# A change to a kernel

A Trainium2 kernel in raw Bass. Each change is traced through the code before it is run; then its result is given, and at the end why.

## The inputs

From the reference program:

~~~python
kernel_name = 'mk_seq_preln_d1_jaxref_r4_237fb2'
~~~

The reference program's inputs, by name, type and shape:

~~~text
L0_attn_x: float32 [4, 1024, 256]
L0_attn_wq: float32 [256, 1024]
L0_attn_wk_down: float32 [256, 64]
L0_attn_wv_down: float32 [256, 64]
L0_attn_wk_up: float32 [32, 128]
L0_attn_wv_up: float32 [32, 128]
L0_attn_wo: float32 [1024, 256]
L0_ffn_attn_mask: bool [1024, 1024]
L0_ffn_Wg: float32 [256, 16]
L0_ffn_Wq: float32 [16, 256, 64]
L0_ffn_bq: float32 [16, 64]
L0_ffn_Wkv: float32 [16, 256, 128]
L0_ffn_bkv: float32 [16, 128]
L0_ffn_Wo: float32 [16, 64, 256]
L0_ffn_bo: float32 [256]
L0_ffn_ln_g: float32 [256]
L0_ffn_ln_b: float32 [256]
~~~

## The kernel

This version passes the check below. Parts that the changes do not touch are left out, as marked.

~~~python
from contextlib import ExitStack
import concourse.bass as bass
from concourse import mybir
B, T, D = 4, 1024, 256
NH, NKV, DH, DL = 8, 2, 128, 32
HG = NH // NKV
P = 128
TT = T // P
CH = 512
NC = T // CH
CT = CH // P
ND = D // P
KS = 3 * DL
KM = KS + 2
EPS = 1e-5
SCALE = DH ** -0.5
MASKED = -(2.0 ** 126)
TILES = [(c, kt) for c in range(NC) for kt in range(CT * (c + 1))]
NE = len(TILES)
def first_query(c, kt):
    return max(0, kt - CT * c) * P
def st_units():
    out = []
    for e, (c, kt) in enumerate(TILES):
        per = max(1, CH // (CH - first_query(c, kt)))
        per = 4 if per >= 4 else per
        out += [(e, h, per) for h in range(0, HG, per)]
    return out
ST = st_units()
NST = len(ST)
ST_END = [1 + max(n for n, u in enumerate(ST) if u[0] == e) for e in range(NE)]
def mx_units():
    out = []
    for t in range(TT):
        w = (t % CT + 1) * P
        per = HG if HG * w <= 2 * CH else 2
        out += [(t, h, per, 1, w) for h in range(0, HG, per)]
        if t >= CT:
            out += [(t, h, 2, 0, CH) for h in range(0, HG, 2)]
    return out
MX = mx_units()
NMX = len(MX)
MX_C0 = sum(u[0] < CT for u in MX)
MX_AT = [1, 2, 2, 2, 1, 1, 2, 2, 2, 1, 3, 1]
MX_FROM = [sum(MX_AT[:e]) for e in range(NE)]
assert sum(MX_AT) == NMX and NMX % 2 == 0 and NST % 2 == 0 and NE == 12
USES_START = ["wqT0", "wqT1", "wqT2", "wqT3", "upT", "wq", "xT0", "xT1", "k0", "qa0", "xT2", "xT3",
              "k1", "qa1", "wo", "v", "qb0", "qb1", "m0"]
SETUP = USES_START.index("xT0")
FIRST, MID, LAST = 0, 1, 2
WINDOW0 = [[], ["m1", "sum1"], ["xT0", "sT1"], ["xT1", "rT1"], ["xT2", "f2"], ["f3", "xT3"], ["m0", "sum0"],
           ["k0", "sT0"], ["qa0", "rT0"], ["k1"], ["qa1"], []]
WINDOW1 = [[], ["m1", "sum1"], ["sT1"], ["rT1", "qb0"], ["qb1"], ["v"], ["m0", "sum0"],
           ["sT0"], ["rT0"], ["f0"], ["f1"], []]
def without(window, *names):
    return [[u for u in uses if u not in names] for uses in window]
USES_AT = {
    FIRST: [without(WINDOW0, "sum1", "sT1", "rT1", "f2", "f3"), WINDOW1],
    MID: [WINDOW0, WINDOW1],
    LAST: [without(WINDOW0, "xT0", "xT1", "xT2", "xT3", "k0", "k1", "qa0", "qa1"),
           without(WINDOW1, "qb0", "qb1", "v", "m0")],
}
USES_END = ["sum1", "sT1", "rT1", "f2", "f3"]
NORM1_AT = [(e, part) for e in range(4) for part in (0, 2)]
ADD_AT = {9: 6, 11: 8}
APPLY_AT = [8, 11]
def program(nc, x_d, wq_d, wkd_d, wvd_d, wku_d, wvu_d, wo_d, lng_d, lnb_d, out_d):
    F, R, BF = mybir.dt.float32, mybir.dt.float32r, mybir.dt.bfloat16
    ACT, ALU, AX = mybir.ActivationFunctionType, mybir.AluOpType, mybir.AxisListType
    with ExitStack() as ctx:
        def sb(name, shape, dtype=F):
            return ctx.enter_context(nc.sbuf_tensor(name, shape, dtype))
        def ps(name, shape, dtype=F):
            return ctx.enter_context(nc.psum_tensor(name, shape, dtype))
        def sem(name):
            return ctx.enter_context(nc.semaphore(name))
        ident = sb("ident", [P, P])
        identb = sb("identb", [P, P], BF)
        maskb = sb("maskb", [P, P], BF)
        ones = sb("ones", [P, DL])
        minus_half = sb("minus_half", [P, B * TT])
        lng = sb("lng", [P, D])
        lnb = sb("lnb", [P, D])
        wqk = sb("wqk", [P, ND, NH * DL])
        wkd = sb("wkd", [P, ND, NKV * DL])
        wvd = sb("wvd", [P, ND, NKV * DL])
        wvo = sb("wvo", [P, NKV, D])
        upT = sb("upT", [P, 2, DL])
        up = sb("up", [DL, 2, DH])
        x = sb("x", [P, B, TT, D])
        xn = sb("xn", [P, TT, D])
        xnT = sb("xnT", [P, ND, T])
        q_hi = sb("q_hi", [P, T], R)
# ... lines 94 to 137 left out
        start_read = [sem(f"start_read{i}") for i in range(4)]
        sh_read = sem("sh_read")
        hi_ready = sem("hi_ready")
        mx_full = sem("mx_full")
        mx_free = sem("mx_free")
        mx_step = sem("mx_step")
        max_ready = sem("max_ready")
        rows_in = sem("rows_in")
        st_full = sem("st_full")
        exp_done = sem("exp_done")
        diag_done = sem("diag_done")
        pair_done = sem("pair_done")
        pv_done = sem("pv_done")
        u_read = sem("u_read")
        wide_ready = sem("wide_ready")
        u_ready = sem("u_ready")
        v_ready = sem("v_ready")
        qstack_in = [[sem(f"qstack_in{g}{c}") for c in range(NC)] for g in range(NKV)]
        kstack_in = [[sem(f"kstack_in{g}{c}") for c in range(NC)] for g in range(NKV)]
        quad_done = sem("quad_done")
        ln_step = sem("ln_step")
        var_ready = sem("var_ready")
        rstd_ready = sem("rstd_ready")
        xn_ready = sem("xn_ready")
        x1_ready = sem("x1_ready")
        x1b_ready = sem("x1b_ready")
        y_ready = sem("y_ready")
        out_done = sem("out_done")
        carrier = sem("carrier")
        def flat(table):
            return [name for e in range(NE) for name in table[e]]
        def wait_apart(eng, *waits):
            for s, v in waits:
                eng.wait_ge(s, v)
                eng.sem_inc(carrier, 1)
        PV_AHEAD, PAIRS_AHEAD, U_AHEAD, Y_AHEAD = 3, 2, 1, 1
        def pv_count(w, tiles):
            return w * NE + (PV_AHEAD + tiles)
        def pair_count(w, pairs):
            return w * (NE // 2) + (PAIRS_AHEAD + pairs)
        def u_count(w, chunks):
            return w * NC + (U_AHEAD + chunks)
        def y_count(b, chunks):
            return b * NC + (Y_AHEAD + chunks)
        def uses_of(kind):
            return sum(len(flat(USES_AT[kind][g])) for g in range(NKV))
        def uses_before(b):
            if isinstance(b, int) and b == 0:
                return 0
            return (b - 1) * uses_of(MID) + uses_of(FIRST)
        def start_bank(name):
            return start_ps[USES_START.index(name) % len(start_ps)]
        def start_sem(name):
            return start_read[USES_START.index(name) % len(start_ps)]
        def start_full(name):
            return USES_START.index(name) + 1
        def wait_start(eng, name):
            eng.wait_ge(start_sem(name), USES_START.index(name) // len(start_ps) + 1)
        def sh_fills(n):
            return n + (len(USES_START) + 1)
        def use_no(b, g, kind, name):
            before = len(flat(USES_AT[kind][0])) if g else 0
            return uses_before(b) + (before + flat(USES_AT[kind][g]).index(name))
        USES_ALL = uses_before(B - 1) + uses_of(LAST)
        def sum0_before(b, g, kind):
            if g:
                return use_no(b, 0, kind, "sum0")
            names = flat(USES_AT[MID][1])
            return uses_before(b) - (len(names) - names.index("sum0"))
        block = ctx.enter_context(nc.Block())
        @block.sync
        def _(sp):
# ... lines 210 to 216 left out
            for b in range(1, B):
                sp.dma_start(x[:, b, :, :], x_d[b].rearrange("(t p) d -> p t d", p=P)).then_inc(x_in, 16)
            sp.dma_start(lng[:, :], lng_d[None, :].to_broadcast([P, D])).then_inc(ln_in, 16)
            sp.dma_start(lnb[:, :], lnb_d[None, :].to_broadcast([P, D])).then_inc(ln_in, 16)
            def stack_q(g, c):
                s = slice(c * CH, (c + 1) * CH)
                for piece, src in enumerate((q_hi, q_hi, q_lo)):
                    sp.dma_start(qs[g][piece * DL:(piece + 1) * DL, c, :, :].bitcast(F), src[:, s].bitcast(F)
                                 ).then_inc(qstack_in[g][c], 16)
            def stack_k(g, c):
                s = slice(c * CH, (c + 1) * CH)
                for piece, src in enumerate((k_hi, k_lo, k_hi)):
                    sp.dma_start(ks[g][piece * DL:(piece + 1) * DL, s].bitcast(F),
                                 src[g * DL:(g + 1) * DL, s].bitcast(F)).then_inc(kstack_in[g][c], 16)
            wait_start(sp, "k0")
            stack_k(0, 0)
            wait_start(sp, "qa0")
            stack_q(0, 0)
            wait_start(sp, "k1")
            stack_k(0, 1)
            wait_start(sp, "qa1")
            stack_q(0, 1)
            stack_k(1, 0)
            stack_k(1, 1)
            wait_start(sp, "qb0")
            stack_q(1, 0)
            wait_start(sp, "qb1")
            stack_q(1, 1)
            def batch(b, kind):
                w = b * 2
                if kind != FIRST:
                    put(b - 1, 1)
                wait_apart(sp, (st_full, w * NST + ST_END[7]),
                           (sh_read, use_no(b, 0, kind, "k0") + 1))
                stack_k(0, 0)
                wait_apart(sp, (sh_read, use_no(b, 0, kind, "qa0") + 1))
                stack_q(0, 0)
                wait_apart(sp, (st_full, w * NST + NST),
                           (sh_read, use_no(b, 0, kind, "k1") + 1))
                stack_k(0, 1)
                wait_apart(sp, (sh_read, use_no(b, 0, kind, "qa1") + 1))
                stack_q(0, 1)
                wait_apart(sp, (st_full, w * NST + (NST + ST_END[3])),
                           (sh_read, use_no(b, 1, kind, "qb0") + 1))
                stack_q(1, 0)
                wait_apart(sp, (st_full, w * NST + (NST + ST_END[7])))
                stack_k(1, 0)
                put(b, 0)
                wait_apart(sp, (st_full, w * NST + 2 * NST))
                stack_k(1, 1)
                wait_apart(sp, (sh_read, use_no(b, 1, kind, "qb1") + 1))
                stack_q(1, 1)
            def put(b, c):
                wait_apart(sp, (y_ready, y_count(b, c + 1)))
                sp.dma_start(out_d.rearrange("b (c t p) d -> b c p t d", c=NC, p=P)[b, c], y[:, :, :]
                             ).then_inc(out_done, 16)
            batch(0, FIRST)
            with sp.Fori(1, B - 1) as b:
                batch(b, MID)
            put(B - 2, 1)
            put(B - 1, 0)
            put(B - 1, 1)
            sp.wait_ge(out_done, 16 * y_count(B, 0))
        @block.tensor
        def _(pe):
            def shared(n):
                if isinstance(n, int) and n == 0:
                    wait_start(pe, USES_START[(len(USES_START) - 1) // 4 * 4])
                else:
                    pe.wait_ge(sh_read, n)
            def starting(name):
                i = USES_START.index(name)
                if i >= len(start_ps):
                    wait_start(pe, USES_START[i - len(start_ps)])
            def st(w, g, n):
                e, h0, nh = ST[n]
                c, kt = TILES[e]
                off = first_query(c, kt)
                width = CH - off
                if n == 0 or ST[n - 1][0] != e:
                    if kt == 0:
                        pe.wait_ge(rows_in, w * 64 + 32 * (c + 1))
                if not (isinstance(w, int) and w == 0 and n < 2):
                    pe.wait_ge(exp_done, w * NST + (n - 1))
                nc.tensor.matmul(st_ps[n % 2][:, 0:nh * width], ks[g][0:KM, kt * P:(kt + 1) * P],
                                 qs[g][0:KM, c, h0:h0 + nh, off:CH], start=True, stop=True).then_inc(st_full, 1)
            def mx(w, bb, g, n):
                t, h0, nh, own, width = MX[n]
                if n == 0:
                    pe.wait_ge(qstack_in[g][0], (bb + 1) * 16 * 3)
                    pe.wait_ge(kstack_in[g][0], (bb + 1) * 16 * 3)
                if n == MX_C0:
                    pe.wait_ge(qstack_in[g][1], (bb + 1) * 16 * 3)
                    pe.wait_ge(kstack_in[g][1], (bb + 1) * 16 * 3)
                if not (isinstance(w, int) and w == 0 and n < 2):
                    pe.wait_ge(mx_free, w * NMX + (n - 1))
                pitch = 2 * CH // nh if width * nh > CH else width
                k0 = (t // CT) * CH if own else 0
                bank = mx_ps[n % 2]
                for i in range(nh):
                    last = nc.tensor.matmul(bank[:, i * pitch:i * pitch + width],
                                            qs[g][0:KS, t // CT, h0 + i, t % CT * P:(t % CT + 1) * P],
                                            ks[g][0:KS, k0:k0 + width], start=True, stop=not own)
                    if own:
                        last = nc.tensor.matmul(bank[:, i * pitch + width - P:i * pitch + width],
                                                identb[:, :], maskb[:, :], start=False, stop=True)
                last.then_inc(mx_full, 1)
            def pv(w, g, e):
                c, kt = TILES[e]
                off = first_query(c, kt)
                slot = e // 2 if e % 2 == 0 else 6 + (e // 2) % 2
                if e == 0:
                    pe.wait_ge(v_ready, w + 1)
                if kt == 0 and not (isinstance(w, int) and w == 0 and c == 0):
                    pe.wait_ge(u_read, u_count(w, c))
                if kt >= CT * c:
                    pe.wait_ge(diag_done, w * TT + (kt + 1))
                else:
                    pe.wait_ge(exp_done, w * NST + ST_END[e])
                for h in range(HG):
                    last = nc.tensor.matmul(u_ps[h * DL:(h + 1) * DL, off:CH], v[g][:, kt, :],
                                            pr[:, slot, h, off:CH], start=kt == 0, stop=kt == CT * (c + 1) - 1)
                last.then_inc(pv_done, 1)
            def sums(w, c):
                pairs = [e for e in range(0, NE, 2) if TILES[e][0] == c]
                if c:
                    pairs = [pairs[0], pairs[-1]]
                    pe.wait_ge(quad_done, w + 1)
                for e in pairs:
                    off = first_query(*TILES[e])
                    pe.wait_ge(pair_done, pair_count(w, e // 2 + 1))
                    for h in range(HG):
                        last = nc.tensor.matmul(sh_ps[h * DL:(h + 1) * DL, off:CH], ones[:, :],
                                                pr[:, e // 2, h, off:CH], start=e == pairs[0], stop=e == pairs[-1])
                return last
            def fill(name, n, w, wn, nb):
                bank = sh_ps
                if n is None:
# ... lines 355 to 360 left out
                if kind == "xT":
                    pe.wait_ge(xn_ready, nb * TT + (1 if n is None else 2 * c - 5))
                    for i in range(2):
                        for d in range(ND):
# ... lines 365 to 388 left out
                elif kind == "m":
                    pe.wait_ge(max_ready, wn * NC + 1 if c == 0 else w * NC + 2)
                    last = nc.tensor.transpose(bank[0:2 * HG * CT, 0:P],
                                               mx_split[:, :, :, :].rearrange("p a h t -> p (a h t)").bitcast(F),
                                               ident[:, :])
                elif kind == "sum":
                    last = sums(w - c, c)
                elif kind == "sT":
                    for t in range(CT):
# ... lines 398 to 439 left out
            last.then_inc(sh_full, 1)
            for name in USES_START[SETUP:]:
                if name == "wo":
                    starting("wo")
                    pe.wait_ge(wo_loaded, 16)
                    for h in range(NH):
                        gg, j = h // HG, h % HG
                        last = nc.tensor.matmul(start_bank("wo")[j * DL:(j + 1) * DL, gg * D:(gg + 1) * D],
                                                upT[:, 1, :], wo_in[:, h, :], start=True, stop=True)
                    last.then_inc(sh_full, 1)
                    continue
                if name == "m0":
                    for i in range(MX_C0):
                        mx(0, 0, 0, i)
                fill(name, None, 0, 0, 0)
            for n in range(ST_END[0]):
                st(0, 0, n)
            for i in range(MX_C0, NMX):
                mx(0, 0, 0, i)
            def batch(b, kind):
                for g in range(NKV):
                    w = b * 2 + g
                    wn = b * 2 + (g + 1)
                    no_m = kind == LAST and g == 1
                    for e in range(NE):
                        units = list(range(ST_END[e - 1], ST_END[e])) if e else []
                        beside = [] if no_m else list(range(MX_FROM[e], MX_FROM[e] + MX_AT[e]))
                        names = list(USES_AT[kind][g][e])
                        for part in range(4):
                            if units:
                                st(w, g, units.pop(0))
                            if part == 1 and names:
                                name = names.pop(0)
                                fill(name, use_no(b, g, kind, name), w, wn, b + 1)
                            if part == 1 and e:
                                pv(w, g, e - 1)
                            if part != 1 and beside:
                                mx(wn, b + g, 1 - g, beside.pop(0))
                            if part == 3 and names:
                                name = names.pop(0)
                                fill(name, use_no(b, g, kind, name), w, wn, b + 1)
                    if not no_m:
                        for n in range(ST_END[0]):
                            st(wn, 1 - g, n)
                    pv(w, g, NE - 1)
            batch(0, FIRST)
            with pe.Fori(1, B - 1) as b:
                batch(b, MID)
            batch(B - 1, LAST)
            for i, name in enumerate(USES_END):
                fill(name, USES_ALL + i, 2 * B, 0, 0)
        @block.scalar
        def _(act):
            def exps(w, e, sum_before, between=None):
                c, kt = TILES[e]
                off = first_query(c, kt)
                width = CH - off
                slot = e // 2 if e % 2 == 0 else 6 + (e // 2) % 2
                first = isinstance(w, int) and w == 0
                if e % 2 == 0:
                    if not first:
                        act.wait_ge(sh_full, sh_fills(sum_before))
                elif not (first and e < 4):
                    act.wait_ge(pv_done, pv_count(w, e - 3))
                    act.wait_ge(pair_done, pair_count(w, e // 2 - 1))
                n0 = ST_END[e - 1] if e else 0
                for n in range(n0, ST_END[e]):
                    _, h0, nh = ST[n]
                    if n == n0 + 2 and between:
                        between()
                    act.wait_ge(st_full, w * NST + (n + 1))
                    nc.scalar.activation(pr[:, slot, h0:h0 + nh, off:CH],
                                         st_ps[n % 2][:, 0:nh * width].rearrange("p (h q) -> p h q", h=nh),
                                         ACT.Exp, scale=SCALE).then_inc(exp_done, 1)
            def copy_u(w, c):
                act.wait_ge(pv_done, pv_count(w, CT if c == 0 else NE))
                if not (isinstance(w, int) and w == 0 and c == 0):
                    act.wait_ge(u_ready, u_count(w, c))
                nc.scalar.activation(u_raw[:, :], u_ps[:, :], ACT.Copy).then_inc(u_read, 1)
            def read(name, n, w, g, nb):
                bank = sh_ps if n is not None else start_bank(name)
                done = sh_read if n is not None else start_sem(name)
                c = int(name[-1]) if name[-1].isdigit() else 0
                kind = name.rstrip("0123456789")
                if kind in ("sT", "rT", "f"):
                    return
                act.wait_ge(sh_full, start_full(name) if n is None else sh_fills(n))
                if kind == "xT":
                    dst = xnT[:, :, 2 * c * P:2 * (c + 1) * P].rearrange("p d (i q) -> p i d q", i=2)
                    nc.scalar.activation(dst, bank[:, :].rearrange("p (i d q) -> p i d q", i=2, d=ND), ACT.Copy
                                         ).then_inc(done, 1)
                elif kind == "k":
                    for gg in range(NKV):
                        if not (isinstance(nb, int) and nb == 0):
                            act.wait_ge(kstack_in[gg][c], nb * 16 * 3)
                    nc.scalar.activation(k_hi[:, c * CH:(c + 1) * CH], bank[0:NKV * DL, :], ACT.Copy
                                         ).then_inc(hi_ready, 1)
                elif kind in ("qa", "qb"):
                    if kind == "qb":
                        act.wait_ge(qstack_in[0][c], (nb + 1) * 16 * 3)
                    elif not (isinstance(nb, int) and nb == 0):
                        act.wait_ge(qstack_in[1][c], nb * 16 * 3)
                    nc.scalar.activation(q_hi[:, c * CH:(c + 1) * CH], bank[:, :], ACT.Copy
                                         ).then_inc(hi_ready, 1)
                elif kind == "sum":
                    nc.scalar.activation(s_raw[:, :], bank[:, :], ACT.Copy).then_inc(done, 1)
                elif kind == "v":
                    if not (isinstance(nb, int) and nb == 0):
                        act.wait_ge(v_ready, nb * 2)
                    nc.scalar.activation(v_both[:, :, :].rearrange("p t n -> p (t n)"), bank[:, :], ACT.Copy
                                         ).then_inc(done, 1)
                else:
                    wm, gm = (w + 1, 1 - g) if c == 0 else (w, g)
                    if not (isinstance(wm, int) and wm == 0 and c == 0):
                        act.wait_ge(rows_in, wm * 64 + 32 * c)
                    nc.scalar.activation(mx_row[:, :], bank[0:2 * HG * CT, 0:P], ACT.Copy).then_inc(done, 1)
                    if n is None:
                        wait_start(act, name)
                    else:
                        act.wait_ge(sh_read, n + 1)
                    for part in range(2):
                        act.dma_start(qs[gm][KS + part:KS + part + 1, c, :, :].rearrange("p h q -> p (h q)")
                                      .rearrange("p (r q) -> p r q", q=P).bitcast(F),
                                      mx_row[part * HG * CT:(part + 1) * HG * CT, :].bitcast(F)
                                      ).then_inc(rows_in, 16)
            def setup(name, dst, src):
                act.wait_ge(sh_full, start_full(name))
                nc.scalar.activation(dst, src, ACT.Copy).then_inc(start_sem(name), 1)
            for n in range(4):
                setup(f"wqT{n}", wqT[:, 2 * n:2 * n + 2, :].rearrange("p h n -> p (h n)"), start_bank(f"wqT{n}")[:, :])
            setup("upT", upT[:, :, :].rearrange("p a l -> p (a l)"), start_bank("upT")[:, 0:2 * DL])
            setup("wq", wqk[:, :, :].rearrange("p d (g l h) -> p (d g) h l", g=NKV, h=HG),
                  start_bank("wq")[:, :].rearrange("p (a h l) -> p a h l", h=HG, l=DL))
            for name in USES_START[SETUP:]:
                if name == "wo":
                    setup("wo", wvo[:, :, :].rearrange("p g n -> p (g n)"), start_bank("wo")[:, :])
                else:
                    read(name, None, -1, 1, 0)
            exps(0, 0, None)
            def batch(b, kind):
                for g in range(NKV):
                    w = b * 2 + g
                    no_before = kind == FIRST and g == 0
                    sums = [None if no_before else sum0_before(b, g, kind),
                            None if no_before else use_no(b, g, kind, "sum1")]
                    for e in range(NE):
                        names = list(USES_AT[kind][g][e])
                        def next_use():
                            if names:
                                name = names.pop(0)
                                read(name, use_no(b, g, kind, name), w, g, b + 1)
                        if e:
                            exps(w, e, sums[TILES[e][0]], next_use if ST_END[e] - ST_END[e - 1] > 2 else None)
                        if e == CT:
                            copy_u(w, 0)
                        next_use()
                        next_use()
                    if g == 0:
                        exps(b * 2 + 1, 0, use_no(b, 0, kind, "sum0"))
                    elif kind != LAST:
                        exps(b * 2 + 2, 0, use_no(b, 1, kind, "sum0"))
                    copy_u(w, 1)
            batch(0, FIRST)
            with act.Fori(1, B - 1) as b:
                batch(b, MID)
            batch(B - 1, LAST)
            read("sum1", USES_ALL, 0, 0, 0)
        @block.vector
        def _(dve):
            def maxima(w, n):
                t, h0, nh, own, width = MX[n]
                pitch = 2 * CH // nh if width * nh > CH else width
                dve.wait_ge(mx_full, w * NMX + (n + 1))
                nc.vector.tensor_reduce(mx_part[:, t // CT, own, h0:h0 + nh, t % CT],
                                        mx_ps[n % 2][:, 0:nh * pitch].rearrange("p (h k) -> p h k", h=nh)[:, :, 0:width],
                                        AX.X, ALU.max).then_inc(mx_free, 1)
            def split_max(w, c, uses_done):
                dve.wait_ge(mx_free, w * NMX + (NMX if c else MX_C0))
                if not (isinstance(uses_done, int) and uses_done == 0):
                    dve.wait_ge(sh_full, uses_done)
                m = mx_part[:, 0, 1, :, :]
                if c:
                    nc.vector.tensor_tensor(mx_all[:, :, :], mx_part[:, 1, 0, :, :], mx_part[:, 1, 1, :, :], ALU.max
                                            ).then_inc(mx_step, 1)
                    dve.wait_ge(mx_step, w * 3 + 2)
                    m = mx_all[:, :, :]
                nc.vector.tensor_scalar(mx_split[:, 0, :, :], m, -1.0, None, ALU.mult).then_inc(mx_step, 1)
                dve.wait_ge(mx_step, w * 3 + (3 if c else 1))
                nc.vector.scalar_tensor_tensor(out=mx_split[:, 1, :, :], in0=m, scalar=-1.0,
                                               in1=mx_split[:, 0, :, :].bitcast(F), op0=ALU.mult, op1=ALU.subtract
                                               ).then_inc(max_ready, 1)
            def norm1_stats(b0, b1, count):
# ... lines 632 to 640 left out
                dve.wait_ge(ln_step, 2 * count)
                nc.vector.tensor_scalar(var1[:, b0:b1, :], mv1[:, b0:b1, :, 1], EPS, None, ALU.add
                                        ).then_inc(var_ready, 1)
            def norm1_apply(bb, tiles):
                for t in tiles:
                    last = nc.vector.tensor_scalar(xn[:, t, :], x[:, bb, t, :], mv1[:, bb, t, 0:1],
                                                   rstd1[:, bb, t:t + 1], ALU.subtract, ALU.mult)
                last.then_inc(xn_ready, 1)
            def add_pair(w, e, h):
                if h == 0:
                    dve.wait_ge(pair_done, pair_count(w, e // 2 + 1))
                first = pr[:, CT // 2, h, :]
                last = nc.vector.tensor_tensor(first, first, pr[:, e // 2, h, :], ALU.add)
                if e == 8 and h == HG - 1:
                    last.then_inc(quad_done, 1)
            def reciprocals(n):
                dve.wait_ge(sh_full, sh_fills(n))
                nc.vector.reciprocal(r_q[:, :, :], sh_ps[:, :].rearrange("p (t h l) -> p t h l", t=CT, h=HG)[:, :, :, 0]
                                     ).then_inc(sh_read, 1)
                dve.wait_ge(sh_read, n + 1)
                nc.vector.tensor_copy(r_wide[:, :, :, :], r_q[:, :, :, None].to_broadcast([P, CT, HG, DL])
                                      ).then_inc(wide_ready, 1)
            def divide(w, g, c, n):
                dve.wait_ge(sh_full, sh_fills(n))
                dve.wait_ge(u_read, u_count(w, c + 1))
                nc.vector.tensor_tensor(uT[g][:, c * CH:(c + 1) * CH], sh_ps[:, :], u_raw[:, :], ALU.mult
                                        ).then_inc(sh_read, 1)
                dve.wait_ge(sh_read, n + 1)
                dve.sem_inc(u_ready, 1)
            def residual(b, j, n):
                dve.wait_ge(sh_full, sh_fills(n))
                two = x[:, b, 2 * j:2 * j + 2, :]
                nc.vector.tensor_tensor(two, sh_ps[:, :].rearrange("p (i d) -> p i d", i=2), two, ALU.add
                                        ).then_inc(sh_read, 1)
                wait_apart(dve, (sh_read, n + 1))
                for t in range(2 * j, 2 * j + 2):
                    last = nc.vector.bn_stats(st2[:, t % CT, :], x[:, b, t, :])
                if j % 2:
                    last.then_inc(ln_step, 1)
            def norm2_stats(steps):
                wait_apart(dve, (ln_step, steps + 1))
                for t in range(CT):
                    last = nc.vector.bn_aggr(mv2[:, t, :], st2[:, t, :])
                last.then_inc(ln_step, 1)
                dve.wait_ge(ln_step, steps + 2)
                nc.vector.tensor_scalar(var2[:, :], mv2[:, :, 1], 1.0 + EPS, EPS * EPS, ALU.mult, ALU.add
                                        ).then_inc(var_ready, 1)
            def norm2_apply(b, c, powers, steps, part):
                if part == 0:
                    dve.wait_ge(out_done, y_count(b, c) * 16)
                if part >= 2:
                    norm2_end(b, c, powers, steps, part)
                    return
                for t in range(2 * part, 2 * part + 2):
                    last = nc.vector.scalar_tensor_tensor(out=y[:, t, :], in0=x[:, b, c * CT + t, :], scalar=mv2[:, t, 0:1],
                                                          in1=lng[:, :], op0=ALU.subtract, op1=ALU.mult)
                if part == 1:
                    last.then_inc(ln_step, 1)
            def norm2_end(b, c, powers, steps, part):
                if part == 2:
                    dve.wait_ge(ln_step, steps + 3)
                    dve.wait_ge(rstd_ready, powers)
                    dve.wait_ge(x1b_ready, b * NC + (c + 1))
                for t in range(2 * part - 4, 2 * part - 2):
                    last = nc.vector.scalar_tensor_tensor(out=y[:, t, :], in0=y[:, t, :], scalar=rstd2[:, t:t + 1],
                                                          in1=x1b[:, t, :], op0=ALU.mult, op1=ALU.add)
                if part == 3:
                    last.then_inc(y_ready, 1)
            def low(name, n, nb):
                c = int(name[-1])
                kind = name.rstrip("0123456789")
                order = ["k0", "qa0", "k1", "qa1", "qb0", "qb1"]
                bank = sh_ps if n is not None else start_bank(name)
                done = sh_read if n is not None else start_sem(name)
                dve.wait_ge(sh_full, start_full(name) if n is None else sh_fills(n))
                dve.wait_ge(hi_ready, nb * len(order) + (order.index(name) + 1))
                s = slice(c * CH, (c + 1) * CH)
# ... lines 718 to 733 left out
            for name in USES_START:
                if name[0] in "kq":
                    low(name, None, 0)
                if name == "qb0":
                    dve.wait_ge(x_in, 16 * (B - 1))
                    norm1_stats(1, B, 2)
            for i in range(MX_C0):
                maxima(0, i)
            split_max(0, 0, 0)
            for i in range(MX_C0, NMX):
                maxima(0, i)
            split_max(0, 1, start_full("m0"))
            dve.wait_ge(rstd_ready, 2)
            dve.wait_ge(ln_in, 2 * 16)
            def use(name, b, g, kind):
                n = use_no(b, g, kind, name)
                w = b * 2 + g
                if name[0] in "kq":
                    low(name, n, b + 1)
                if name[:2] == "sT":
                    reciprocals(n)
                if name == "rT0":
                    divide(w, g, 0, n)
                if name == "rT1":
                    divide(w - 1, 1 - g, 1, n)
                if name[0] == "f":
                    residual(b - int(name[1]) // 2, int(name[1]), n)
            def batch(b, kind):
                steps, powers = (4, 2) if kind == FIRST else (b * 6 + 1, b * 2 + 1)
                for g in range(NKV):
                    w = b * 2 + g
                    wn = b * 2 + (g + 1)
                    no_m = kind == LAST and g == 1
                    for e in range(NE):
                        units = [] if no_m else list(range(MX_FROM[e], MX_FROM[e] + MX_AT[e]))
                        names = list(USES_AT[kind][g][e])
                        for part in range(4):
                            if g == 0 and kind != LAST and (e, part) in NORM1_AT:
                                norm1_apply(b + 1, [NORM1_AT.index((e, part))])
                            if part == 1 and names:
                                use(names.pop(0), b, g, kind)
                            if part != 1 and units:
                                maxima(wn, units.pop(0))
                            if e in ADD_AT:
                                add_pair(w, ADD_AT[e], part)
                            if part == 3 and names:
                                use(names.pop(0), b, g, kind)
                            if e == APPLY_AT[g] and (g or kind != FIRST):
                                norm2_apply(b - 1 if g == 0 else b, 1 - g, powers + 1, steps, part)
                        if MX_FROM[e] < MX_C0 <= MX_FROM[e] + MX_AT[e] and not no_m:
                            split_max(wn, 0, sh_fills(use_no(b, g, kind, "m1")))
                        if e == NE - 1 and not no_m:
                            split_max(wn, 1, sh_fills(use_no(b, g, kind, "m0")))
                        if ("f3" if g == 0 else "f1") in USES_AT[kind][g][e]:
                            norm2_stats(steps)
                        if e == APPLY_AT[g] and (g or kind != FIRST):
                            steps, powers = steps + 3, powers + 1
                return steps, powers
            batch(0, FIRST)
            with dve.Fori(1, B - 1) as b:
                batch(b, MID)
            steps, powers = batch(B - 1, LAST)
            reciprocals(USES_ALL + 1)
            divide(2 * B - 1, 1, 1, USES_ALL + 2)
            residual(B - 1, 2, USES_ALL + 3)
            residual(B - 1, 3, USES_ALL + 4)
            norm2_stats(steps)
            for part in range(4):
                norm2_apply(B - 1, 1, powers + 1, steps, part)
        @block.gpsimd
        def _(pool):
            pool.sem_inc(pair_done, PAIRS_AHEAD)
            pool.sem_inc(y_ready, Y_AHEAD)
            pool.sem_inc(out_done, 16 * Y_AHEAD)
            nc.gpsimd.memset(ident[:, :], 0.0).then_inc(const_step, 1)
            nc.gpsimd.memset(maskb[:, :], 0.0).then_inc(const_step, 1)
            pool.wait_ge(const_step, 2)
            nc.gpsimd.affine_select(out=ident[:, :], in_=ident[:, :], compare_op=ALU.not_equal, fill=1.0, base=0,
                                    pattern=[[-1, P]], channel_multiplier=1).then_inc(const_step, 1)
            nc.gpsimd.affine_select(out=maskb[:, :], in_=maskb[:, :], compare_op=ALU.is_ge, fill=MASKED, base=0,
                                    pattern=[[-1, P]], channel_multiplier=1).then_inc(const_step, 1)
            pool.wait_ge(const_step, 4)
            nc.gpsimd.tensor_copy(identb[:, :], ident[:, :]).then_inc(consts_ready, 1)
            def rsqrt(out, in_, n, count):
                pool.wait_ge(var_ready, count)
                nc.gpsimd.tensor_tensor(out, in_, minus_half[:, 0:n], ALU.pow).then_inc(rstd_ready, 1)
            def has_diagonal(e):
                return TILES[e][1] >= CT * TILES[e][0]
            def diagonal(w, e):
                c, kt = TILES[e]
                off = first_query(c, kt)
                slot = e // 2 if e % 2 == 0 else 6 + (e // 2) % 2
                wait_apart(pool, (exp_done, w * NST + ST_END[e]))
                blk = pr[:, slot, :, off:off + P]
                nc.gpsimd.affine_select(out=blk, in_=blk, compare_op=ALU.is_ge, fill=0.0, base=0,
                                        pattern=[[0, HG], [1, P]], channel_multiplier=-1).then_inc(diag_done, 1)
            def pair(w, e):
                c, kt = TILES[e]
                off = first_query(c, kt)
                pool.wait_ge(pv_done, pv_count(w, e))
                if kt >= CT * c:
                    pool.wait_ge(diag_done, w * TT + (kt + 1))
                else:
                    pool.wait_ge(exp_done, w * NST + ST_END[e])
                even = pr[:, e // 2, :, off:CH]
                nc.gpsimd.tensor_tensor(even, even, pr[:, 6 + (e // 2) % 2, :, off:CH], ALU.add).then_inc(pair_done, 1)
            def take_v(g):
                nc.gpsimd.tensor_copy(v[g][:, :, :], v_both[:, :, g * DL:(g + 1) * DL]).then_inc(v_ready, 1)
            def add_bias(b, c, reads):
                pool.wait_ge(sh_read, reads)
                pool.wait_ge(y_ready, y_count(b, c))
                nc.gpsimd.tensor_tensor(x1b[:, :, :], x[:, b, c * CT:(c + 1) * CT, :], lnb[:, None, :].to_broadcast([P, CT, D]), ALU.add
                                        ).then_inc(x1b_ready, 1)
            pool.wait_ge(consts_ready, 2)
# ... lines 848 to 855 left out
            def batch(b, kind):
                powers = 2 if kind == FIRST else b * 2 + 1
                for g in range(NKV):
                    w = b * 2 + g
                    for e in range(1, NE):
                        if e % 2:
                            if has_diagonal(e):
                                diagonal(w, e)
                            if e + 1 < NE and has_diagonal(e + 1):
                                diagonal(w, e + 1)
                            if e + 1 == NE and not (kind == LAST and g == 1):
# ... lines 867 to 874 left out
                    if g and kind != LAST:
                        wait_apart(pool, (pv_done, pv_count(w, NE)),
                                   (sh_read, use_no(b, 1, kind, "v") + 1))
                        take_v(0)
# ... lines 879 to 886 left out
def kernel(L0_attn_x, L0_attn_wq, L0_attn_wk_down, L0_attn_wv_down, L0_attn_wk_up, L0_attn_wv_up, L0_attn_wo,
# ... lines 888 to 896 left out
    for name, a in given.items():
        a = np.ascontiguousarray(a)
        arrays[f"in_{name}"] = a
        args.append(nc.dram_tensor(f"in_{name}", a.shape, mybir.dt.from_np(a.dtype), kind="ExternalInput").ap())
    out = nc.dram_tensor("out_y", (B, T, D), mybir.dt.float32, kind="ExternalOutput").ap()
# ... lines 902 to 905 left out
~~~

## The check

Each version is built for the chip and then run in the instruction-level simulator with its race detector on. The run must end, and the outputs must be finite and agree with the reference within bounds. A version can fail by a data race, a semaphore race, a deadlock, NaN or inf, wrong values, a read of memory that it has not written, or a refusal by the build. The simulator fills memory that was never written with NaN and refuses most reads of bytes that still belong to an earlier tile.

## Change 1, to the kernel above

~~~diff
--- before.py
+++ after.py
@@ -48,22 +48,22 @@
               "k1", "qa1", "wo", "v", "qb0", "qb1", "m0"]
 SETUP = USES_START.index("xT0")
 FIRST, MID, LAST = 0, 1, 2
-WINDOW0 = [[], ["m1", "sum1"], ["xT0", "sT1"], ["xT1", "rT1"], ["xT2", "f2"], ["f3", "xT3"], ["m0", "sum0"],
-           ["k0", "sT0"], ["qa0", "rT0"], ["k1"], ["qa1"], []]
-WINDOW1 = [[], ["m1", "sum1"], ["sT1"], ["rT1", "qb0"], ["qb1"], ["v"], ["m0", "sum0"],
-           ["sT0"], ["rT0"], ["f0"], ["f1"], []]
+WINDOW0 = [["", ""], ["m1", "sum1"], ["sT1", "xT0"], ["rT1", "xT1"], ["f2", "xT2"], ["f3", "xT3"],
+           ["sum0", "m0"], ["sT0", ""], ["rT0", "k0"], ["", "qa0"], ["", ""], ["", ""]]
+WINDOW1 = [["", ""], ["m1", "sum1"], ["sT1", "k1"], ["rT1", "qa1"], ["", "v"], ["sum0", ""],
+           ["m0", "sT0"], ["", "rT0"], ["qb0", "f0"], ["", "f1"], ["qb1", ""], ["", ""]]
 def without(window, *names):
-    return [[u for u in uses if u not in names] for uses in window]
+    return [["" if u in names else u for u in uses] for uses in window]
 USES_AT = {
     FIRST: [without(WINDOW0, "sum1", "sT1", "rT1", "f2", "f3"), WINDOW1],
     MID: [WINDOW0, WINDOW1],
-    LAST: [without(WINDOW0, "xT0", "xT1", "xT2", "xT3", "k0", "k1", "qa0", "qa1"),
-           without(WINDOW1, "qb0", "qb1", "v", "m0")],
+    LAST: [without(WINDOW0, "xT0", "xT1", "xT2", "xT3", "k0", "qa0"),
+           without(WINDOW1, "k1", "qa1", "qb0", "qb1", "v", "m0")],
 }
 USES_END = ["sum1", "sT1", "rT1", "f2", "f3"]
 NORM1_AT = [(e, part) for e in range(4) for part in (0, 2)]
 ADD_AT = {9: 6, 11: 8}
-APPLY_AT = [8, 11]
+APPLY_AT = [7, 11]
 def program(nc, x_d, wq_d, wkd_d, wvd_d, wku_d, wvu_d, wo_d, lng_d, lnb_d, out_d):
     F, R, BF = mybir.dt.float32, mybir.dt.float32r, mybir.dt.bfloat16
     ACT, ALU, AX = mybir.ActivationFunctionType, mybir.AluOpType, mybir.AxisListType
@@ -165,7 +165,7 @@
         out_done = sem("out_done")
         carrier = sem("carrier")
         def flat(table):
-            return [name for e in range(NE) for name in table[e]]
+            return [name for e in range(NE) for name in table[e] if name]
         def wait_apart(eng, *waits):
             for s, v in waits:
                 eng.wait_ge(s, v)
@@ -252,9 +252,9 @@
                 wait_apart(sp, (sh_read, use_no(b, 0, kind, "qa0") + 1))
                 stack_q(0, 0)
                 wait_apart(sp, (st_full, w * NST + NST),
-                           (sh_read, use_no(b, 0, kind, "k1") + 1))
+                           (sh_read, use_no(b, 1, kind, "k1") + 1))
                 stack_k(0, 1)
-                wait_apart(sp, (sh_read, use_no(b, 0, kind, "qa1") + 1))
+                wait_apart(sp, (sh_read, use_no(b, 1, kind, "qa1") + 1))
                 stack_q(0, 1)
                 wait_apart(sp, (st_full, w * NST + (NST + ST_END[3])),
                            (sh_read, use_no(b, 1, kind, "qb0") + 1))
@@ -464,20 +464,18 @@
                     for e in range(NE):
                         units = list(range(ST_END[e - 1], ST_END[e])) if e else []
                         beside = [] if no_m else list(range(MX_FROM[e], MX_FROM[e] + MX_AT[e]))
-                        names = list(USES_AT[kind][g][e])
+                        names = USES_AT[kind][g][e]
                         for part in range(4):
                             if units:
                                 st(w, g, units.pop(0))
-                            if part == 1 and names:
-                                name = names.pop(0)
-                                fill(name, use_no(b, g, kind, name), w, wn, b + 1)
+                            if part == 1 and names[0]:
+                                fill(names[0], use_no(b, g, kind, names[0]), w, wn, b + 1)
                             if part == 1 and e:
                                 pv(w, g, e - 1)
                             if part != 1 and beside:
                                 mx(wn, b + g, 1 - g, beside.pop(0))
-                            if part == 3 and names:
-                                name = names.pop(0)
-                                fill(name, use_no(b, g, kind, name), w, wn, b + 1)
+                            if part == 3 and names[1]:
+                                fill(names[1], use_no(b, g, kind, names[1]), w, wn, b + 1)
                     if not no_m:
                         for n in range(ST_END[0]):
                             st(wn, 1 - g, n)
@@ -583,17 +581,18 @@
                     sums = [None if no_before else sum0_before(b, g, kind),
                             None if no_before else use_no(b, g, kind, "sum1")]
                     for e in range(NE):
-                        names = list(USES_AT[kind][g][e])
-                        def next_use():
-                            if names:
-                                name = names.pop(0)
+                        names = USES_AT[kind][g][e]
+                        def read_use(name):
+                            if name:
                                 read(name, use_no(b, g, kind, name), w, g, b + 1)
                         if e:
-                            exps(w, e, sums[TILES[e][0]], next_use if ST_END[e] - ST_END[e - 1] > 2 else None)
+                            many = ST_END[e] - ST_END[e - 1] > 2
+                            exps(w, e, sums[TILES[e][0]], (lambda: read_use(names[0])) if many else None)
+                            if not many:
+                                read_use(names[0])
                         if e == CT:
                             copy_u(w, 0)
-                        next_use()
-                        next_use()
+                        read_use(names[1])
                     if g == 0:
                         exps(b * 2 + 1, 0, use_no(b, 0, kind, "sum0"))
                     elif kind != LAST:
@@ -766,18 +765,18 @@
                     no_m = kind == LAST and g == 1
                     for e in range(NE):
                         units = [] if no_m else list(range(MX_FROM[e], MX_FROM[e] + MX_AT[e]))
-                        names = list(USES_AT[kind][g][e])
+                        names = USES_AT[kind][g][e]
                         for part in range(4):
                             if g == 0 and kind != LAST and (e, part) in NORM1_AT:
                                 norm1_apply(b + 1, [NORM1_AT.index((e, part))])
-                            if part == 1 and names:
-                                use(names.pop(0), b, g, kind)
+                            if part == 1 and names[0]:
+                                use(names[0], b, g, kind)
                             if part != 1 and units:
                                 maxima(wn, units.pop(0))
                             if e in ADD_AT:
                                 add_pair(w, ADD_AT[e], part)
-                            if part == 3 and names:
-                                use(names.pop(0), b, g, kind)
+                            if part == 3 and names[1]:
+                                use(names[1], b, g, kind)
                             if e == APPLY_AT[g] and (g or kind != FIRST):
                                 norm2_apply(b - 1 if g == 0 else b, 1 - g, powers + 1, steps, part)
                         if MX_FROM[e] < MX_C0 <= MX_FROM[e] + MX_AT[e] and not no_m:
~~~

### Trace

1. Diff hunks in order.
 - WINDOW0/WINDOW1: now two slots per e, position 0 = part 1 and position 1 = part 3. "k1" and "qa1" move from g=0 (e=9, 10) to g=1 (e=2, 3). qb0 moves to e=8, qb1 to e=10, v to e=4, sum0 of g=1 to e=5, and several part positions swap. All of these share `sh_ps`, `sh_full`, `sh_read`.
 - `without`: blanks names instead of dropping them. USES_AT[LAST]: k1 and qa1 are removed from window 1. APPLY_AT[0] goes 8 -> 7 (y, mv2, rstd2).
 - `flat`: skips blanks.
 - SP: the waits before `stack_k(0, 1)` and `stack_q(0, 1)` use `use_no(b, 1, ...)`.
 - PE batch: fixed positions for `fill`. ACT batch: `read_use` on the two positions. DVE batch: `use` on the two positions.

2. Numbering. `flat` drops blanks, and `use_no` adds `len(flat(USES_AT[kind][0]))` for g=1. FIRST g=0 keeps xT0, xT1, xT2, xT3, sum0, m0, sT0, rT0, k0, qa0, plus m1: 11 names, in the order m1, xT0, xT1, xT2, xT3, sum0, m0, sT0, rT0, k0, qa0 (numbers 0 to 10). WINDOW1 gives m1=11, sum1=12, sT1=13, k1=14, rT1=15, qa1=16, v=17, sum0=18, m0=19, sT0=20, rT0=21, qb0=22, f0=23, f1=24, qb1=25. All three engines iterate positions 0 then 1 for each e, so the fill order equals the numbering. No off-by-one appears here.

3. Lookups by name. SP asks for k0 and qa0 with g=0 and k1, qa1, qb0, qb1 with g=1, and each is in the matching table for FIRST and MID. LAST does not run SP's `batch`, so the removed names are not looked up there. `sum0_before` needs "sum0" in MID g=1 and finds it. The numbering question ends without a failure.

4. k1 and qa1 are now produced in g=1. Who consumes their stacks, and how early? `mx` has
 `if n == MX_C0: pe.wait_ge(qstack_in[g][1], (bb + 1) * 16 * 3)` and the same for `kstack_in[g][1]`.
 The PE batch calls `mx(wn, b + g, 1 - g, ...)`. In g=1 that is group 0 of the next batch with bb = b+1, so at b=0 the thresholds are (1+1)*48 = 96 on `qstack_in[0][1]` and `kstack_in[0][1]`.

5. The value of MX_C0. Units with t<4: t=0 has w=128, 4*128=512 <= 1024, one unit. t=1 has w=256, 1024 <= 1024, one unit. t=2 has w=384, 1536 > 1024, per=2, two units. t=3 has two units. Hence MX_C0 = 6. For t=4..7 the own units are 1, 1, 2, 2 and the extra ones two each, 14 in all, so NMX = 20, which matches `sum(MX_AT) == NMX`.

6. The position of unit 6. MX_AT = [1,2,2,2,1,1,2,2,2,1,3,1] gives MX_FROM = [0,1,3,5,7,8,9,11,13,15,16,19]. At e=3 `beside` is [5, 6]. `if part != 1 and beside` issues unit 5 at part 0 and unit 6 at part 2. Part 3 has nothing left of `beside`.

7. The position of the qa1 fill in g=1: WINDOW1[3] = ["rT1", "qa1"]. `if part == 3 and names[1]` issues `fill("qa1", 16, ...)` at part 3 of e=3, after unit 6 on the same PE stream. k1, at WINDOW1[2] position 1, is filled at e=2 part 3, before unit 6.

8. Could `qstack_in[0][1]` reach 96 without that fill? Its increments come only from `stack_q(0, 1)` on SP: three DMAs of 16 at the start (48), then 48 more in each `batch`. The second set, in batch(0, FIRST), sits behind
 `wait_apart(sp, (sh_read, use_no(b, 1, kind, "qa1") + 1))`, that is `sh_read >= 17`.
 Could `sh_read` reach 17 otherwise? It counts one read per shared-bank fill: ACT and DVE wait on `sh_full >= sh_fills(n)` before reading use n, and `reciprocals`, `divide` and `residual` each wait for `sh_read` n+1 after their own increment. After use 15 (rT1, part 1 of e=3) it stands at 16 at most. Use 16 needs PE's fill of qa1. The interior of `low` is left out, but its printed head, `dve.wait_ge(sh_full, ... sh_fills(n))`, precedes any increment it may make.

9. So the cycle at b=0, g=1, e=3 is: PE at mx unit 6 waits for `qstack_in[0][1] >= 96`; SP's second `stack_q(0, 1)` waits for `sh_read >= 17`; use 16's reader waits for PE's sh_full increment; that fill stands behind unit 6 in PE's program order. A waiting PE stream does not pass its wait, and matmuls start in program order according to the Trainium skill's TensorE page. Every schedule meets this.

10. Is the condition bypassed in this trip? `no_m = kind == LAST and g == 1` is false for FIRST, so units do run. Before the change, qa1 was filled at e=10 of g=0, well before g=1's unit 6, so the same wait was satisfiable. For g=0 the unit 6 wait is on group 1 at bb=0, value 48, from the startup stacks, and it closes.

11. Can something stop the run before e=3 of g=1? mx unit 0 in g=1 e=0 waits for k0 and qa0 stacks of (b+1): uses 9 and 10 are filled at e=8 part 3 and e=9 part 3 of g=0, and SP's `stack_q(0, 0)` follows with st_full NST not required. SP's `stack_k(0, 1)` then waits for k1's read, fill 14 at e=2, fine. The interior of `fill` for these kinds is left out.

12. Data ordering on the way. q_hi chunk 1 is overwritten by qa1 only after `act.wait_ge(qstack_in[1][1], nb * 48)`, value 48 from startup. k_hi waits on both `kstack_in` values: for gg=1 c=1 with nb=1 this is 48, from startup. Window 0 now fills sum0 at e=6 part 1, needing pairs at e=0 and 2, long issued by Pool. g=1 sum0 at e=5 needs `pair_count(w, 2)`, whose pair for e=2 depends on `pv_done` for tile 2 and the exps of tile 3, both issued before. rT0 of g=0 at e=8 has `copy_u(w, 0)` at e=4 behind it. None of these stops the machine earlier.

13. APPLY_AT[0]=7 acts only when `g or kind != FIRST`, so in batch 0 it is inert; a fault there could appear only from b=1 on, which is never reached.

14. Weighing: the certain circular wait among PE, SP and the qa1 reader in the first batch comes before any possible later fault. Forecast: the kernel will hang, with PE at the `qstack_in[0][1]` wait of mx unit 6.

Verdict before the run: it deadlocks (chance of passing: 2 in 100).

### Result

The version deadlocked.

~~~text
DeadlockException: Deadlock detected!
simulate(): machine quiescent with 6 timeline(s) still parked — deadlock:
  Core 0: PE waits for SP, SP waits for ACT, ACT waits for PE.
  The program has branches, so an instruction said to be still to come may never run.
  Core 0: PE is stuck at I-898 (EventSemaphore, just before kernel.py:317): qstack_in01 (Sem130) is 48 and must be >= 96. SP I-115 (DMACopy, kernel.py:224) would add 16, but comes 1 instruction after I-114, where SP is stuck; 5 more instructions would add to it.
  Core 0: SP is stuck at I-114 (EventSemaphore, just before kernel.py:224): sh_read (Sem113) is 16 and must be >= 17. ACT I-2986 (Activation, kernel.py:547) would add 1, but comes 10 instructions after I-2970, where ACT is stuck; 64 more instructions would add to it.
  Core 0: ACT is stuck at I-2970 (EventSemaphore, just before kernel.py:540): sh_full (Sem108) is 35 and must be >= 36. PE I-909 (Matmult, kernel.py:381) would add 1, but comes 10 instructions after I-898, where PE is stuck; 64 more instructions would add to it.
  Core 0: PL is stuck at I-5230 (EventSemaphore, just before kernel.py:838): pv_done (Sem124) is 18 and must be >= 20. PE I-922 (Matmult, kernel.py:337) would add 1, but comes 19 instructions after I-898, where PE is stuck; 56 more instructions would add to it.
  Core 0: DVE is stuck at I-4137 (TensorReduce, kernel.py:612): mx_full (Sem115) is 46 and must be >= 47. PE I-906 (Matmult, kernel.py:321) would add 1, but comes 8 instructions after I-898, where PE is stuck; 73 more instructions would add to it.
~~~

## Trying a fix

Step 9 found it: PE waits for `qstack_in01` (48, needs 96), SP for `sh_read` (16, needs 17), ACT for `sh_full` (35, needs 36), all behind unit 6. A repair must put the `qa1` fill before that unit.

~~~diff
--- before.py
+++ after.py
@@ -51,5 +51,5 @@
 WINDOW0 = [["", ""], ["m1", "sum1"], ["sT1", "xT0"], ["rT1", "xT1"], ["f2", "xT2"], ["f3", "xT3"],
            ["sum0", "m0"], ["sT0", ""], ["rT0", "k0"], ["", "qa0"], ["", ""], ["", ""]]
-WINDOW1 = [["", ""], ["m1", "sum1"], ["sT1", "k1"], ["rT1", "qa1"], ["", "v"], ["sum0", ""],
+WINDOW1 = [["", ""], ["m1", "sum1"], ["sT1", "k1"], ["qa1", "rT1"], ["", "v"], ["sum0", ""],
            ["m0", "sT0"], ["", "rT0"], ["qb0", "f0"], ["", "f1"], ["qb1", ""], ["", ""]]
 def without(window, *names):
~~~

`qa1` is filled and read at part 1, before unit 6 at part 2 on PE and DVE, so SP can add the missing 48. Counts follow, since `use_no` reads the table. `rT1` moves to part 3, still ahead of `copy_u(w, 0)` at tile 4, which needs its `u_ready`. Startup and earlier-batch stacks satisfy the `qa1` read. The remaining risk is `APPLY_AT` at 7 against left-out Pool lines, never reached before. Chance of passing: 83 in 100.

The patched version passed the check.

The run confirms that the one-line swap cures the deadlock in the simulator, and that `APPLY_AT` at 7 passes beside the left-out Pool lines; the patched version was not run on a chip. `k1` and `qa1` stay in group 1. The patch gives up `rT1`'s place at part 1, and only `pv(w, g, 2)` stands on PE between the `qa1` fill and unit 6.

## Why change 1 failed

The deciding rule is from the code: a producer's fill must precede, in PE's stream, the wait that is fed by it through other engines. Before the change, `k1` and `qa1` were filled at e=9 and e=10 of g=0, and all of g=0 precedes unit 6 of g=1. A chip would hang too: the Trainium skill's page on debugging hangs lists unsatisfiable semaphore waits as a cause.

The trace in hindsight. The forecast of a deadlock was right, and for the real cause. Steps 6 to 9 decided it, and they hold against the message and the recount. Step 8 leans partly on the left-out interior of `low`; the message confirms its count. Step 11 notes that `fill` is partly left out; the failing run settles that nothing stopped PE before unit 6. Step 13's change to `APPLY_AT` stays in the patched version, which passed with it.

To carry over. When a fill is moved to a later window on an in-order engine, find every wait on that engine fed by the fill through other engines, and compare part by part within the same step which is issued first.
